# A change to a kernel

A Trainium2 kernel in raw Bass. Each change is traced through the code before it is run; then its result is given, and at the end why.

## The inputs

From the reference program:

~~~python
kernel_name = 'mk_prb_d1_jaxref_r8_66ae17'
_drawn_inputs = setup_inputs
def setup_inputs(seed: int=0):
    np.random.seed(seed)
    _w = jnp.asarray
    def _L0_attn_setup():
        import jax, jax.numpy as jnp
        import numpy as np
        HIDDEN = 256
        HEADS = 16
        HEAD_DIM = HIDDEN // HEADS
        NEG = -10000000000.0
        key = jax.random.key(seed)
        k1, k2, k3 = jax.random.split(key, 3)
        x = jax.random.normal(k1, (2, 256, HIDDEN), dtype=jnp.float32)
        w_qkv = jax.random.normal(k2, (HIDDEN, 3 * HIDDEN), dtype=jnp.float32) / np.sqrt(HIDDEN)
        w_out = jax.random.normal(k3, (HIDDEN, HIDDEN), dtype=jnp.float32) / np.sqrt(HIDDEN)
        return {'x': x, 'w_qkv': w_qkv, 'w_out': w_out}
    _L0_attn_in = _L0_attn_setup()
    def _L0_ffn_setup():
        import jax, jax.numpy as jnp
        import numpy as np
        BF16 = jnp.bfloat16
        E4M3 = jnp.float8_e4m3fn
        FEATURES = 256
        HIDDEN = 1024
        B, S = (4, 256)
        def _qdot(x, w, out_dtype=BF16):
            return jnp.dot(x.astype(E4M3), w.astype(E4M3), preferred_element_type=out_dtype)
        key = jax.random.key(seed)
        k1, k2, k3 = jax.random.split(key, 3)
        x = jax.random.normal(k1, (B, S, FEATURES), dtype=BF16)
        w_gating = jax.random.normal(k2, (2, FEATURES, HIDDEN), dtype=jnp.float32) / np.sqrt(FEATURES)
        w_linear = jax.random.normal(k3, (HIDDEN, FEATURES), dtype=jnp.float32) / np.sqrt(HIDDEN)
        return {'x': x, 'w_gating': w_gating, 'w_linear': w_linear}
    _L0_ffn_in = _L0_ffn_setup()
    _d = {'L0_attn_x': _L0_attn_in['x'], 'L0_attn_w_qkv': _L0_attn_in['w_qkv'], 'L0_attn_w_out': _L0_attn_in['w_out'], 'L0_ffn_w_gating': _L0_ffn_in['w_gating'], 'L0_ffn_w_linear': _L0_ffn_in['w_linear']}
    _x0 = _d['L0_attn_x']
    _d['L0_attn_x'] = jax.random.normal(jax.random.fold_in(jax.random.key(seed), 1), (16, 256, 256), dtype=_x0.dtype)
    del _x0
    return _d
def setup_inputs(seed=0):
    import zlib
    import numpy as np
    out = dict(_drawn_inputs(seed))
    spreads = {}
    factors = {}
    for name, (base, spread) in spreads.items():
        noise = np.random.default_rng([zlib.crc32(name.encode()), seed]).standard_normal(out[name].shape)
        drawn = base * np.exp(spread * noise) if base else spread * noise
        out[name] = jnp.asarray(drawn.astype(out[name].dtype))
    for name, factor in factors.items():
        out[name] = (out[name] * factor).astype(out[name].dtype)
    return out
~~~

## The kernel

This version passes the check below. Parts that the changes do not touch are left out, as marked.

~~~python
from contextlib import ExitStack
import concourse.bass as bass
from concourse import mybir
F32 = mybir.dt.float32
F32R = mybir.dt.float32r
BF16 = mybir.dt.bfloat16
FP8 = mybir.dt.float8e4
ALU = mybir.AluOpType
ACT = mybir.ActivationFunctionType
AXIS_X = mybir.AxisListType.X
P = 128
EPS = 1e-5
MASKED = -1e30
def attention_ffn(nc, x, w_qkv, w_out, w_gating, w_linear, out):
    B, S, D = x.shape
    H = 16
    DH = D // H
    HID = w_linear.shape[0]
    KD = D // P
    TILES = B * S // P
    CT = 4
    C = CT * P
    CHUNKS = TILES // CT
# ... lines 24 to 30 stand in the diff
    ROW = P // 2 - 1
    WARM_UP = 30
    Q_SCALE = DH ** -0.5
    QLO, QHI, KHI, KLO = range(4)
    x_tiles = x.rearrange("b (t p) d -> p (b t) d", p=P)
    out_tiles = out.rearrange("b (t p) d -> b p t d", p=P)
    xt_store = nc.dram_tensor("xt_store", (B, P, 2 * KD, S), F32, kind="Internal").ap()
    ctx = ExitStack()
    with ctx:
        def sb(name, shape, dt):
            return ctx.enter_context(nc.sbuf_tensor(name, shape, dt))
        def sem(name):
            return ctx.enter_context(nc.semaphore(name))
        xres = sb("xres", [P, TILES, D], F32)
        stack = [sb(f"stack{i}", [P, PAIRS, 2, S], F32R) for i in range(NB)]
        arena = sb("arena", [P, UNITS, 2, 512], F32)
        wg_raw = arena[:, :, :, :].rearrange("p n e b -> p (n e b)")[:, 0:2 * KD * HID].rearrange("p (g k n) -> p g k n", g=2, k=KD)
        wl_raw = arena[:, :, :, :].rearrange("p n e b -> p (n e b)")[:, 2 * KD * HID:2 * KD * HID + J * D].rearrange("p (j n) -> p j n", j=J)
        w_raw = sb("w_raw", [P, KD, 4 * D], F32)
        wq_part = sb("wq_part", [P, 2, KD, 4 * D], F32R)
        wg8 = sb("wg8", [P, 2, KD, HID], FP8)
        wl8 = sb("wl8", [P, J, D], FP8)
        xn = sb("xn", [P, CT, D], F32)
# ... lines 54 to 57 left out
        ffn = sb("ffn", [P, 2, 2, D], BF16)
        stats = sb("stats", [P, CT, 6], F32)
        mean_var = sb("mean_var", [P, CT, 2], F32)
        var_eps = sb("var_eps", [P, CT], F32)
        rstd = sb("rstd", [P, CT], F32)
        minus_half = sb("minus_half", [P, CT], F32)
        ident = sb("ident", [P, P], F32)
        zeros = sb("zeros", [2 * DH, S], F32)
        causal = sb("causal", [P, QT, P], BF16)
        masked = sb("masked", [P, 3, 512], BF16)
        xs = [sb(f"xs{i}", [P, 2, KD, S], F32R) for i in range(2)]
# ... lines 69 to 79 stand in the diff
        max_ps, exp_ps, pv_ps, misc = ps[:, 0:3, :], ps[:, 3:5, :], ps[:, 5, :], ps[:, 6:8, :]
        down_ps = [misc[:, 0, :], misc[:, 1, :]]
        x0_in = [sem(f"x0_in{i}") for i in range(2)]
        x_in = [sem(f"x_in{i}") for i in range(CHUNKS - 1)]
        wg_in = [sem(f"wg_in{i}") for i in range(2)]
        wl_in, wq_in = sem("wl_in"), sem("wq_in")
        wg_cast = [sem(f"wg_cast{i}") for i in range(2)]
        wl_cast, wq_scaled, wq_hi_done, wq_split = sem("wl_cast"), sem("wq_scaled"), sem("wq_hi_done"), sem("wq_split")
        const_step, consts = sem("const_step"), sem("consts")
        stats_step, stats_done, eps_added, rstd_done, xn_done = sem("stats_step"), sem("stats_done"), sem("eps_added"), sem("rstd_done"), sem("xn_done")
        xt_ready, xt_hi, x8_done, xt_lo, xt_stored = sem("xt_ready"), sem("xt_hi"), sem("x8_done"), sem("xt_lo"), sem("xt_stored")
        gate_ready, up_ready, gelu_done, act_done = sem("gate_ready"), sem("up_ready"), sem("gelu_done"), sem("act_done")
        down_ready, ffn_done, residual_done = sem("down_ready"), sem("ffn_done"), sem("residual_done")
        xs_in = [sem(f"xs_in{i}") for i in range(2)]
        qk_ready = [sem(f"qk_ready{i}") for i in range(2)]
        qk_hi = [sem(f"qk_hi{i}") for i in range(2)]
        qk_lo = [sem(f"qk_lo{i}") for i in range(2)]
        v_ones, stack_zero, stack_ones = sem("v_ones"), sem("stack_zero"), sem("stack_ones")
# ... lines 98 to 109 stand in the diff
            for c in range(CHUNKS):
                step(c, c < CHUNKS - 1, c < CHUNKS - 2)
                if c >= CHUNKS - 3 and c < CHUNKS - 1:
                    project(c - CHUNKS + 3)
        def at(c, n):
            return isinstance(c, int) and c == n
        def by_head(w, which):
            return w.rearrange("p (g j u d) -> p g u d j", g=2, u=2, d=DH) if which < 2 else w
        def by_row(w, which):
            return w.rearrange("p (g u d j) -> p g u d j", g=2, u=2, d=DH) if which < 2 else w
        def settled(eng):
            eng.nop(nofuse=True)
        def has(b):
            return 0 <= b < B
        @block.sync
        def _(sp):
            def load_x(c, n, done):
                sp.dma_start(xres[:, c * CT:(c + n) * CT, :], x_tiles[:, c * CT:(c + n) * CT, :]).then_inc(done, 16)
            for i in range(2):
                half = slice(i * CT // 2, (i + 1) * CT // 2)
                sp.dma_start(xres[:, half, :], x_tiles[:, half, :]).then_inc(x0_in[i], 16)
# ... lines 131 to 137 left out
            sp.dma_start(wl_raw, w_linear.rearrange("(j p) n -> p j n", p=P)).then_inc(wl_in, 16)
# ... lines 139 to 148 left out
            sp.dma_start(w_raw[:, :, 3 * D:4 * D], w_out.rearrange("(k p) n -> p k n", p=P)).then_inc(wq_in, 16)
            load_x(4, 1, x_in[3])
            for c in range(1, CHUNKS - 3):
# ... lines 152 to 154 left out
                if c == 1:
                    sp.wait_ge(v_ones, 4)
                sp.dma_start(stack[c - 1][3:P:4, :, :, :].rearrange("p j a s -> p (j a) s").bitcast(F32),
                             zeros[:, :].unsqueeze(1).broadcast_to([2 * DH, 2 * PAIRS, S])).then_inc(stack_zero, 16)
            sp.wait_ge(stack_zero, 16 * NB)
# ... lines 160 to 163 left out
            def load_xs(b):
                if b >= 2:
                    sp.wait_ge(v_ready, b - 1)
                if b == 2:
                    sp.wait_ge(xt_stored, 16 * (B - 4))
                if b == 3:
                    sp.wait_ge(xt_stored, 16 * B)
                sp.dma_start(xs[b % 2][:, :, :, :].rearrange("p a k s -> p (a k) s").bitcast(F32),
                             xt_store[b]).then_inc(xs_in[b % 2], 16)
            def fill_stack(b, g):
                sp.wait_ge(qk_lo[g], b + 1)
                if b >= NB:
                    sp.wait_ge(exp_ready, UNITS * (b - NB) + 3 * (g + 1))
                half = slice(4 * g, 4 * g + 4)
# ... lines 178 to 186 stand in the diff
            sp.wait_ge(xt_stored, 16 * (B - 6))
            load_xs(0)
            load_xs(1)
            store_xt(CHUNKS - 3)
            for g in range(2):
                fill_stack(0, g)
            store_xt(CHUNKS - 2)
            load_xs(2)
            sp.wait_ge(stack_ones, 16 * NB)
# ... lines 196 to 212 stand in the diff
        def _(pool):
            chain = [0]
            def link(ins):
                chain[0] += 1
                ins.then_inc(const_step, 1)
                pool.wait_ge(const_step, chain[0])
            nc.gpsimd.memset(minus_half[:], -0.5)
            nc.gpsimd.memset(ident[:], 0.0)
            link(nc.gpsimd.memset(causal[:], 0.0))
            link(nc.gpsimd.affine_select(ident[:], ident[:], pattern=[[1, P]], compare_op=ALU.not_equal, fill=1.0,
                                         base=0, channel_multiplier=-1))
            nc.gpsimd.affine_select(causal[:, 1, :], causal[:, 1, :], pattern=[[-1, P]], compare_op=ALU.is_ge,
                                    fill=MASKED, base=0, channel_multiplier=1).then_inc(consts, 1)
            def find_rstd(c):
                pool.wait_ge(stats_done, c + 1)
                settled(pool)
                nc.gpsimd.tensor_scalar(var_eps[:], mean_var[:, :, 1], EPS, None, ALU.add).then_inc(eps_added, 1)
# ... lines 230 to 233 left out
            def step(c, has_next, has_stats):
                if has_stats:
                    find_rstd(c + 2)
                for i in range(2):
                    pool.wait_ge(ffn_done, 2 * c + i + 1)
                    t = c * CT + 2 * i
                    nc.gpsimd.tensor_tensor(xres[:, bass.ds(t, 2), :], xres[:, bass.ds(t, 2), :], ffn[:, i],
                                            ALU.add).then_inc(residual_done, 1)
                if at(c, 1):
                    pool.wait_ge(wq_in, 32)
# ... lines 244 to 259 stand in the diff
                return xres[:, bass.ds(c * CT + i, 1), :].rearrange("p a d -> p (a d)")
            def find_stats(c, i):
                if at(c, 0) and i % 2 == 0:
                    dve.wait_ge(x0_in[i // 2], 16)
                elif i == 0:
# ... lines 265 to 268 left out
            def aggregate(c):
                dve.wait_ge(stats_step, c + 1)
                settled(dve)
                for i in range(CT):
                    last = nc.vector.bn_aggr(mean_var[:, i, :], stats[:, i, :])
                last.then_inc(stats_done, 1)
            def normalize(c, i):
                if i == 0:
                    dve.wait_ge(rstd_done, c + 1)
                    if not at(c, 0):
                        dve.wait_ge(xt_ready, KD * c)
# ... lines 280 to 283 left out
            def split_xt(c):
                for k in range(KD):
                    dve.wait_ge(xt_hi, KD * c + k + 1)
                    nc.vector.tensor_tensor(xt_part[:, 1, k, :], xt_ps[k][:], xt_part[:, 0, k, :].bitcast(F32),
                                            ALU.subtract).then_inc(xt_lo, 1)
# ... lines 289 to 304 left out
            def split_wq(i):
                cols = slice(i * D, (i + 1) * D)
                dve.wait_ge(wq_hi_done, i + 1)
                for k in range(KD):
                    last = nc.vector.tensor_tensor(by_row(wq_part[:, 1, k, cols], i), by_head(w_raw[:, k, cols], i),
                                                   by_row(wq_part[:, 0, k, cols].bitcast(F32), i), ALU.subtract)
                last.then_inc(wq_split, 1)
            def step(c, has_next, has_stats):
                for j in range(J):
# ... lines 314 to 316 left out
                    nc.vector.tensor_tensor(act8[:, j, :], up_ps[j % 2][:], gate[:, j % 2, :], ALU.mult, saturate=False).then_inc(act_done, 1)
# ... lines 318 to 322 left out
                    for i in range(CT):
                        find_stats(c + 2, i)
                if has_next:
                    split_xt(c + 1)
                if has_stats:
# ... lines 328 to 402 stand in the diff
                for k in range(KD):
                    act.wait_ge(xt_ready, KD * c + k + 1)
                    settled(act)
                    nc.scalar.copy(x8[:, k, :], xt_ps[k][:], saturate=False).then_inc(x8_done, 1)
                if c >= 1:
                    act.wait_ge(xt_stored, 16 * (C // S) * c)
                for k in range(KD):
                    nc.scalar.copy(xt_part[:, 0, k, :], xt_ps[k][:]).then_inc(xt_hi, 1)
            evacuate_xt(0)
            def step(c, has_next, has_stats):
                for j in range(J):
# ... lines 414 to 417 left out
                    if at(c, 0) and j == 1:
                        half = slice(HID // 2, HID)
                        act.wait_ge(wg_in[1], 16)
                        nc.scalar.copy(wg8[:, 0, :, half], wg_raw[:, 0, :, half], saturate=False).then_inc(wg_cast[1], 1)
                    if at(c, 0) and j >= J // 2:
                        rows = slice(2 * j - J, 2 * j - J + 2)
                        act.wait_ge(wl_in, 16)
                        nc.scalar.copy(wl8[:, rows, :], wl_raw[:, rows, :], saturate=False).then_inc(wl_cast, 1)
                    if 2 <= c <= 5 and j == 4:
                        if c == 2:
                            act.wait_ge(wq_scaled, 1)
                        cols = slice((c - 2) * D, (c - 1) * D)
                        for k in range(KD):
                            last = nc.scalar.copy(by_row(wq_part[:, 0, k, cols], c - 2), by_head(w_raw[:, k, cols], c - 2))
                        last.then_inc(wq_hi_done, 1)
                if has_next:
                    evacuate_xt(c + 1)
                for i in range(2):
                    act.wait_ge(down_ready, 2 * c + i + 1)
# ... lines 437 to 447 stand in the diff
                    act.wait_ge(v_ones, 3)
# ... lines 449 to 496 stand in the diff
                pe.wait_ge(xn_done, c + 1)
                for k in range(KD):
                    if c >= 1:
                        pe.wait_ge(xt_lo, KD * (c - 1) + k + 1)
                    for i in range(CT):
                        last = nc.tensor.transpose(xt_ps[k][:, i * P:(i + 1) * P], xn[:, i, k * P:(k + 1) * P], ident[:])
                    last.then_inc(xt_ready, 1)
            pe.wait_ge(consts, 1)
            def keep_warm(n):
                for i in range(n):
                    nc.tensor.transpose(gate_ps[1][:, 0:P], ident[:], ident[:])
# ... lines 508 to 511 left out
            def step(c, has_next, has_stats):
                started = c >= 1
                pe.wait_ge(x8_done, KD * (c + 1))
                for j in range(J):
# ... lines 516 to 520 left out
                    for k in range(KD):
                        last = nc.tensor.matmul(gate_ps[j % 2][:], wg8[:, 0, k, j * P:(j + 1) * P], x8[:, k, :],
                                                start=(k == 0), stop=(k == KD - 1))
                    last.then_inc(gate_ready, 1)
# ... lines 525 to 527 left out
                    for k in range(KD):
                        last = nc.tensor.matmul(up_ps[j % 2][:], wg8[:, 1, k, j * P:(j + 1) * P], x8[:, k, :],
                                                start=(k == 0), stop=(k == KD - 1))
                    last.then_inc(up_ready, 1)
                if has_next:
                    transpose_x(c + 1)
                if not started:
# ... lines 535 to 541 stand in the diff
                    for t in range(2):
                        for j in range(J):
                            tok = (2 * i + t) * P
                            if i == t == 0 and j in (0, J - 1):
                                pe.wait_ge(act_done, J * c + (J - 1 if j == 0 else J))
                                settled(pe)
                            last = nc.tensor.matmul(down_ps[i][:, t * D:(t + 1) * D], act8[:, j, tok:tok + P], wl8[:, j, :],
                                                    start=(j == 0), stop=(j == J - 1))
                    last.then_inc(down_ready, 1)
            TERMS = [(a, z, kt) for a, z in ((0, 0), (0, 1), (1, 0)) for kt in range(KD)]
            def project_qk(b, u):
                if u == 0:
                    pe.wait_ge(xs_in[b % 2], 16 * (b // 2 + 1))
# ... lines 555 to 561 stand in the diff
                for t in range(QT):
                    for i, (a, z, kt) in enumerate(TERMS):
                        last = nc.tensor.matmul(misc[:, 0, t * D:(t + 1) * D], xs[b % 2][:, z, kt, t * P:(t + 1) * P],
                                                wq_part[:, a, kt, 2 * D:3 * D], start=(i == 0), stop=(i == len(TERMS) - 1))
                last.then_inc(v_ready, 1)
# ... lines 567 to 578 stand in the diff
                st = stack[b % NB]
                if n % 3 == 0:
                    pe.wait_ge(stacked[n // 3], 48 * (b + 1))
                if 2 * unit - 1 >= 1:
                    pe.wait_ge(max_done, 2 * unit - 1)
                heads, qt = (4, 0) if n % 3 == 0 else (2, 1)
                width = 512 // heads
                j0 = n // 3 * 4 + (n % 3 - 1) * 2 if qt else n // 3 * 4
                for i in range(heads):
                    for u in range(2):
                        rows = slice(64 * u, 64 * u + ROW)
                        last = nc.tensor.matmul(max_ps[:, (2 * unit + u) % 3, i * width:(i + 1) * width],
                                                st[rows, j0 + i, 0, qt * P:(qt + 1) * P], st[rows, j0 + i, 1, 0:width],
                                                start=True, stop=True)
                last.then_inc(max_ready, 1)
# ... lines 594 to 601 stand in the diff
                width = 512 // heads
                j0 = n // 3 * 4 if kt else n // 3 * 4 + (n % 3 - 1) * 2
                for i in range(heads):
                    for u in range(2):
                        rows = slice(64 * u, 64 * u + ROW + 1)
                        last = nc.tensor.matmul(exp_ps[:, u, i * width:(i + 1) * width],
# ... lines 608 to 715 stand in the diff
    import numpy as _np
    import concourse.bacc as _bacc
    from concourse import mybir as _mybir
    from concourse.bass_utils import run_bass_kernel_spmd as _run
# ... lines 720 to 732 left out
~~~

## The check

Each version is built for the chip and then run in the instruction-level simulator with its race detector on. The run must end, and the outputs must be finite and agree with the reference within bounds. A version can fail by a data race, a semaphore race, a deadlock, NaN or inf, wrong values, a read of memory that it has not written, or a refusal by the build. The simulator fills memory that was never written with NaN and refuses most reads of bytes that still belong to an earlier tile.

## Change 1, to the kernel above

~~~diff
--- before.py
+++ after.py
@@ -24,7 +24,6 @@
     J = HID // P
     QT = S // P
     HG = 4
-    G = H // HG
     PAIRS = H // 2
     UNITS = 6
     NB = 4
@@ -69,11 +68,13 @@
         qk_part = sb("qk_part", [P, 2, 4, S], F32R)
         v_aug = [sb(f"v_aug{i}", [P, QT, H, 2 * DH], F32) for i in range(3)]
         row_max = sb("row_max", [P, 2, QT, H], F32)
-        neg_max = sb("neg_max", [H, S], F32R)
-        o_raw = w_raw[:, 1, :].rearrange("p (g s) -> p g s", g=G)
+        neg_max = [sb(f"neg_max{i}", [PAIRS, S], F32R) for i in range(2)]
+        qk_raw = w_raw[:, 1, :].rearrange("p (g a s) -> p g a s", g=2, a=2)
         y = [w_raw[:, 0, i * QT * D:(i + 1) * QT * D].rearrange("p (t d) -> p t d", t=QT) for i in range(2)]
-        r_den = sb("r_den", [P, QT, H], F32)
-        o_norm = xn[:, 0:QT, :]
+        r_den = sb("r_den", [P, H], F32)
+        o_by_q = xn[:, 0:2, :].rearrange("p t s -> p (t s)")
+        ot_raw = xn[:, 2:4, :]
+        o_norm = sb("o_norm", [P, S], F32)
         ot_part = xt_part[:, :, :, 0:S]
         ps = ctx.enter_context(nc.psum_tensor("ps", [P, 8, 512], F32))
         gate_ps, up_ps, xt_ps = [ps[:, i, :] for i in (0, 1)], [ps[:, i, :] for i in (2, 3)], [ps[:, i, :] for i in (4, 5)]
@@ -98,12 +99,16 @@
         v_ready, v_done = sem("v_ready"), sem("v_done")
         stacked = [sem(f"stacked{i}") for i in range(2)]
         max_ready, max_done = sem("max_ready"), sem("max_done")
-        maxt_ready, neg_done, neg_in = sem("maxt_ready"), sem("neg_done"), sem("neg_in")
-        exp_ready, exp_done, p_masked = sem("exp_ready"), sem("exp_done"), sem("p_masked")
-        pv_ready, o_raw_done = sem("pv_ready"), sem("o_raw_done")
-        o_ready, den_done, o_norm_done = sem("o_ready"), sem("den_done"), sem("o_norm_done")
-        ot_ready, ot_hi, ot_lo = sem("ot_ready"), sem("ot_hi"), sem("ot_lo")
-        y_ready, y_done = sem("y_ready"), sem("y_done")
+        qk_copied = [sem(f"qk_copied{i}") for i in range(2)]
+        maxt_ready = [sem(f"maxt_ready{i}") for i in range(2)]
+        neg_done = [sem(f"neg_done{i}") for i in range(2)]
+        neg_in = [sem(f"neg_in{i}") for i in range(2)]
+        exp_ready, exp_done = sem("exp_ready"), sem("exp_done")
+        p_masked = [sem(f"p_masked{i}") for i in range(2)]
+        pv_ready, o_by_q_done = sem("pv_ready"), sem("o_by_q_done")
+        den_done, o_norm_done = sem("den_done"), sem("o_norm_done")
+        ot_ready, ot_hi, ot_lo, ot_used = sem("ot_ready"), sem("ot_hi"), sem("ot_lo"), sem("ot_used")
+        y_ready, y_copied, y_done = sem("y_ready"), sem("y_copied"), sem("y_done")
         y_stored = [sem(f"y_stored{i}") for i in range(2)]
         block = ctx.enter_context(nc.Block())
         def ffn_steps(step, project):
@@ -178,9 +183,10 @@
                 for slot, parts in enumerate((slice(QHI, KLO), slice(QHI, KLO + 1, 2), slice(QLO, KLO, 2))):
                     sp.dma_start(stack[b % NB][slot:P:4, half, :, :].bitcast(F32),
                                  qk_part[:, g, parts, :].bitcast(F32)).then_inc(stacked[g], 16)
-            def place_max(b):
-                sp.wait_ge(neg_done, b + 1)
-                sp.dma_start(stack[b % NB][ROW:P:64, :, 0, :].bitcast(F32), neg_max[:, :].bitcast(F32)).then_inc(neg_in, 16)
+            def place_max(b, c):
+                sp.wait_ge(neg_done[c], b + 1)
+                sp.dma_start(stack[b % NB][ROW:P:64, 4 * c:4 * c + 4, 0, :].bitcast(F32),
+                             neg_max[c][:, :].bitcast(F32)).then_inc(neg_in[c], 16)
             def store_y(b):
                 sp.wait_ge(y_done, b + 1)
                 sp.dma_start(out_tiles[b], y[b % 2][:, :, :]).then_inc(y_stored[b % 2], 16)
@@ -196,17 +202,19 @@
             for g in range(2):
                 fill_stack(1, g)
             store_xt(CHUNKS - 1)
-            for s in range(B + 4):
-                if has(s - 1):
-                    place_max(s - 1)
+            for s in range(B + 5):
+                if s >= 2 and has(s):
+                    fill_stack(s, 1)
+                if has(s - 1):
+                    place_max(s - 1, 1)
                 if s >= 1 and has(s + 1):
-                    fill_stack(s + 1, 1)
-                if has(s - 3):
-                    store_y(s - 3)
-                if has(s + 2):
-                    fill_stack(s + 2, 0)
+                    fill_stack(s + 1, 0)
                 if has(s + 3):
                     load_xs(s + 3)
+                if has(s - 4):
+                    store_y(s - 4)
+                if has(s):
+                    place_max(s, 0)
             for i in range(2):
                 sp.wait_ge(y_stored[i], 16 * (B // 2))
         @block.gpsimd
@@ -244,16 +252,48 @@
                     nc.gpsimd.tensor_scalar(w_raw[:, :, 0:D], w_raw[:, :, 0:D], Q_SCALE, None, ALU.mult).then_inc(wq_scaled, 1)
             nc.gpsimd.memset(zeros[:, :], 0.0).then_inc(v_ones, 1)
             nc.gpsimd.memset(v_aug[2][:, :, :, :], 1.0).then_inc(v_ones, 1)
-            ffn_steps(step, lambda b: None)
+            def split_qk(b, g):
+                pool.wait_ge(qk_hi[g], b + 1)
+                nc.gpsimd.tensor_tensor(qk_part[:, g, QLO:KLO + 1:3, :], qk_raw[:, g, :, :], qk_part[:, g, QHI:KLO, :].bitcast(F32),
+                                        ALU.subtract).then_inc(qk_lo[g], 1)
+            def first_batches(b):
+                for g in range(2):
+                    split_qk(b, g)
+            ffn_steps(step, first_batches)
             def mask(b, n):
                 pool.wait_ge(exp_done, UNITS * b + n + 1)
                 width = P if n % 3 == 0 else 2 * P
                 diag = arena[:, n, :, :].rearrange("p e (h q) -> p (e h) q", q=width)[:, :, 0:P]
                 nc.gpsimd.affine_select(diag, diag, pattern=[[0, 1024 // width], [1, P]], compare_op=ALU.is_ge, fill=0.0,
-                                        base=0, channel_multiplier=-1).then_inc(p_masked, 1)
-            for b in range(B):
-                for n in range(UNITS):
-                    mask(b, n)
+                                        base=0, channel_multiplier=-1).then_inc(p_masked[n // 3], 1)
+            def split_ot(b, c):
+                pool.wait_ge(ot_hi, 2 * b + c + 1)
+                nc.gpsimd.tensor_tensor(ot_part[:, 1, c, :], ot_raw[:, c, :], ot_part[:, 0, c, :].bitcast(F32),
+                                        ALU.subtract).then_inc(ot_lo, 1)
+            def add_x(b):
+                pool.wait_ge(y_copied, b + 1)
+                nc.gpsimd.tensor_tensor(y[b % 2][:, :, :], y[b % 2][:, :, :], xres[:, b * QT:(b + 1) * QT, :], ALU.add).then_inc(y_done, 1)
+            for s in range(B + 5):
+                if has(s - 2):
+                    mask(s - 2, 5)
+                if has(s - 3):
+                    split_ot(s - 3, 1)
+                if s >= 1 and has(s + 1):
+                    split_qk(s + 1, 0)
+                if has(s - 1):
+                    mask(s - 1, 1)
+                    mask(s - 1, 2)
+                if has(s - 4):
+                    add_x(s - 4)
+                if s >= 1 and has(s + 1):
+                    split_qk(s + 1, 1)
+                if has(s - 1):
+                    mask(s - 1, 3)
+                    mask(s - 1, 4)
+                if has(s - 2):
+                    split_ot(s - 2, 0)
+                if has(s):
+                    mask(s, 0)
         @block.vector
         def _(dve):
             def tile(c, i):
@@ -328,75 +368,59 @@
                     aggregate(c + 2)
                 if 2 <= c <= 5:
                     split_wq(c - 2)
-            def split_qk(b, u):
-                dve.wait_ge(qk_hi[u], b + 1)
-                nc.vector.tensor_tensor(qk_part[:, u, QLO:KLO + 1:3, :], misc[:, 1 - u, :].rearrange("p (a s) -> p a s", a=2),
-                                        qk_part[:, u, QHI:KLO, :].bitcast(F32), ALU.subtract).then_inc(qk_lo[u], 1)
-            def first_batches(b):
-                for g in range(2):
-                    split_qk(b, g)
-            ffn_steps(step, first_batches)
+            ffn_steps(step, lambda b: None)
             def find_max(b, n):
                 dve.wait_ge(max_ready, UNITS * b + n + 1)
+                if n == 0 and b >= 2:
+                    dve.wait_ge(maxt_ready[1], b - 1)
                 heads, qt = (4, 0) if n % 3 == 0 else (2, 1)
                 width = 512 // heads
                 j0 = n // 3 * 4 + (n % 3 - 1) * 2 if qt else n // 3 * 4
                 for u in range(2):
                     place = (2 * (UNITS * b + n) + u) % 3
                     for i in range(heads):
-                        col = PAIRS * u + j0 + i
+                        col = PAIRS * (n // 3) + 4 * u + j0 % 4 + i
                         last = nc.vector.tensor_tensor_reduce(
                             masked[:, place, i * width:(i + 1) * width], max_ps[:, place, i * width:(i + 1) * width],
                             causal[:, 1 - qt:2, :].rearrange("p a k -> p (a k)"), 1.0, -3e38,
                             ALU.add, ALU.max, row_max[:, b % 2, qt, col:col + 1])
                     last.then_inc(max_done, 1)
-            def negate_max(b):
-                dve.wait_ge(maxt_ready, b + 1)
+            def o_to_rows(b, c):
+                dve.wait_ge(pv_ready, 2 * b + c + 1)
+                nc.vector.transpose(o_by_q, pv_ps).then_inc(o_by_q_done, 1)
+            def normalize_o(b, c):
+                done = 2 * b + c + 1
+                o = o_by_q.rearrange("p (k e) -> p k e", e=2 * DH)
+                dve.wait_ge(o_by_q_done, done)
+                nc.vector.reciprocal(r_den[:, :], o[:, :, DH]).then_inc(den_done, 1)
+                dve.wait_ge(den_done, done)
+                nc.vector.tensor_tensor(o_norm[:, :].rearrange("p (k u d) -> p u k d", u=2, d=DH),
+                                        o.rearrange("p (u k) e -> p u k e", u=2)[:, :, :, 0:DH],
+                                        r_den[:, :].rearrange("p (u k) -> p u k", u=2).unsqueeze(3).broadcast_to([P, 2, S // 32, DH]),
+                                        ALU.mult).then_inc(o_norm_done, 1)
+                dve.wait_ge(o_norm_done, done)
                 if b >= 1:
-                    dve.wait_ge(neg_in, 16 * b)
-                nc.vector.tensor_scalar(neg_max[:, :], misc[0:H, 0, 0:S], -1.0, None, ALU.mult).then_inc(neg_done, 1)
-            def normalize_o(b):
-                o_ps = misc[:, :, :].rearrange("p t (h e) -> p t h e", h=H)
-                dve.wait_ge(o_ready, b + 1)
-                nc.vector.reciprocal(r_den[:], o_ps[:, :, :, DH]).then_inc(den_done, 1)
-                dve.wait_ge(den_done, b + 1)
-                nc.vector.tensor_tensor(o_norm[:, :, :].rearrange("p t (h d) -> p (t h) d", h=H),
-                                        misc[:, :, :].rearrange("p t (h e) -> p (t h) e", h=H)[:, :, 0:DH],
-                                        r_den[:, :, :].rearrange("p t h -> p (t h)").unsqueeze(2).broadcast_to([P, QT * H, DH]),
-                                        ALU.mult).then_inc(o_norm_done, 1)
-            def split_ot(b):
-                dve.wait_ge(ot_hi, b + 1)
-                nc.vector.tensor_tensor(ot_part[:, 1], misc[:, 1, :].rearrange("p (c s) -> p c s", c=KD),
-                                        ot_part[:, 0].bitcast(F32), ALU.subtract).then_inc(ot_lo, 1)
-            def add_y(b):
-                dve.wait_ge(y_ready, b + 1)
-                if b >= 2:
-                    dve.wait_ge(y_stored[b % 2], 16 * (b // 2))
-                nc.vector.tensor_tensor(y[b % 2][:, :, :], misc[:, 1, :].rearrange("p (t d) -> p t d", t=QT),
-                                        xres[:, b * QT:(b + 1) * QT, :], ALU.add).then_inc(y_done, 1)
-            for s in range(B + 4):
-                if has(s - 3):
-                    split_ot(s - 3)
+                    dve.wait_ge(ot_lo, done - 2)
+                nc.vector.transpose(ot_raw[:, c, :], o_norm[:, :]).then_inc(ot_ready, 1)
+            for s in range(B + 3):
                 if has(s - 1):
                     find_max(s - 1, 5)
-                if s >= 1 and has(s + 1):
-                    split_qk(s + 1, 1)
-                if has(s - 3):
-                    add_y(s - 3)
-                if has(s - 1):
-                    negate_max(s - 1)
+                if has(s - 2):
+                    o_to_rows(s - 2, 0)
                 if has(s):
                     find_max(s, 0)
                     find_max(s, 1)
-                if has(s + 2):
-                    split_qk(s + 2, 0)
+                if has(s - 2):
+                    normalize_o(s - 2, 0)
                 if has(s):
                     find_max(s, 2)
+                if has(s - 2):
+                    o_to_rows(s - 2, 1)
+                if has(s):
                     find_max(s, 3)
+                    find_max(s, 4)
                 if has(s - 2):
-                    normalize_o(s - 2)
-                if has(s):
-                    find_max(s, 4)
+                    normalize_o(s - 2, 1)
         @block.scalar
         def _(act):
             def evacuate_xt(c):
@@ -437,11 +461,16 @@
                     if c >= 1:
                         act.wait_ge(residual_done, 2 * c + i - 1)
                     nc.scalar.copy(ffn[:, i], down_ps[i].rearrange("p (t d) -> p t d", t=2)).then_inc(ffn_done, 1)
-            def evacuate_qk(b, u):
-                act.wait_ge(qk_ready[u], b + 1)
+            def copy_qk(b, g):
+                act.wait_ge(qk_ready[g], b + 1)
                 if b >= 1:
-                    act.wait_ge(stacked[u], 48 * b)
-                nc.scalar.copy(qk_part[:, u, QHI:KLO, :], misc[:, 1 - u, :].rearrange("p (a s) -> p a s", a=2)).then_inc(qk_hi[u], 1)
+                    act.wait_ge(qk_lo[g], b)
+                nc.scalar.copy(qk_raw[:, g, :, :], misc[:, 1, :].rearrange("p (a s) -> p a s", a=2)).then_inc(qk_copied[g], 1)
+            def round_qk(b, g):
+                act.wait_ge(qk_copied[g], b + 1)
+                if b >= 1:
+                    act.wait_ge(stacked[g], 48 * b)
+                nc.scalar.copy(qk_part[:, g, QHI:KLO, :], qk_raw[:, g, :, :]).then_inc(qk_hi[g], 1)
             def evacuate_v(b):
                 act.wait_ge(v_ready, b + 1)
                 if b < 3:
@@ -449,48 +478,68 @@
                 else:
                     act.wait_ge(pv_ready, 2 * (b - 2))
                 nc.scalar.copy(v_aug[b % 3][:, :, :, 0:DH], misc[:, 0, :].rearrange("p (t h d) -> p t h d", t=QT, h=H)).then_inc(v_done, 1)
-            def save_o(b, u):
-                act.wait_ge(pv_ready, 2 * b + u + 1)
+            def negate_max(b, c):
+                act.wait_ge(maxt_ready[c], b + 1)
                 if b >= 1:
-                    act.wait_ge(o_ready, b)
-                nc.scalar.copy(o_raw[:, 2 * u:2 * u + 2, :], pv_ps.rearrange("p (g s) -> p g s", g=2)).then_inc(o_raw_done, 1)
+                    act.wait_ge(neg_in[c], 16 * b)
+                nc.scalar.mul(neg_max[c][:, :], misc[0:PAIRS, 1 - c, 0:S], -1.0).then_inc(neg_done[c], 1)
             def exponent(b, n):
                 act.wait_ge(exp_ready, UNITS * b + n + 1)
                 if b >= 1 and n % 3 == 0:
                     act.wait_ge(pv_ready, 2 * (b - 1) + n // 3 + 1)
                 nc.scalar.activation(arena[:, n, :, :], exp_ps, ACT.Exp).then_inc(exp_done, 1)
-            def round_ot(b):
-                act.wait_ge(ot_ready, b + 1)
+            def round_ot(b, c):
+                act.wait_ge(ot_ready, 2 * b + c + 1)
                 if b == 0:
                     act.wait_ge(xt_stored, 16 * B)
-                nc.scalar.copy(ot_part[:, 0], misc[:, 1, :].rearrange("p (c s) -> p c s", c=KD)).then_inc(ot_hi, 1)
+                else:
+                    act.wait_ge(ot_used, 2 * b + c - 1)
+                nc.scalar.copy(ot_part[:, 0, c, :], ot_raw[:, c, :]).then_inc(ot_hi, 1)
+            def copy_y(b):
+                act.wait_ge(y_ready, b + 1)
+                if b >= 2:
+                    act.wait_ge(y_stored[b % 2], 16 * (b // 2))
+                nc.scalar.copy(y[b % 2][:, :, :], misc[:, 0, :].rearrange("p (t d) -> p t d", t=QT)).then_inc(y_copied, 1)
             def first_batches(b):
-                for g in range(2):
-                    evacuate_qk(b, g)
+                copy_qk(b, 0)
+                round_qk(b, 0)
                 if b == 0:
                     evacuate_v(0)
+                copy_qk(b, 1)
+                round_qk(b, 1)
             ffn_steps(step, first_batches)
             for s in range(B + 4):
+                if has(s - 1):
+                    negate_max(s - 1, 1)
+                    exponent(s - 1, 1)
                 if has(s - 3):
-                    round_ot(s - 3)
+                    round_ot(s - 3, 1)
                 if s >= 1 and has(s + 1):
-                    evacuate_qk(s + 1, 1)
-                if has(s - 2):
-                    exponent(s - 2, 3)
-                    save_o(s - 2, 0)
-                    exponent(s - 2, 4)
-                    exponent(s - 2, 5)
-                if has(s + 2):
-                    evacuate_qk(s + 2, 0)
-                if has(s - 1):
-                    exponent(s - 1, 0)
+                    copy_qk(s + 1, 1)
+                if has(s - 1):
+                    exponent(s - 1, 2)
                 if has(s + 1):
                     evacuate_v(s + 1)
+                if has(s - 1):
+                    exponent(s - 1, 3)
+                if has(s):
+                    negate_max(s, 0)
                 if has(s - 2):
-                    save_o(s - 2, 1)
-                if has(s - 1):
-                    exponent(s - 1, 1)
-                    exponent(s - 1, 2)
+                    round_ot(s - 2, 0)
+                if has(s - 1):
+                    exponent(s - 1, 4)
+                if s >= 1 and has(s + 1):
+                    round_qk(s + 1, 1)
+                if has(s - 1):
+                    exponent(s - 1, 5)
+                if has(s - 3):
+                    copy_y(s - 3)
+                if has(s + 2):
+                    copy_qk(s + 2, 0)
+                if has(s):
+                    exponent(s, 0)
+                if has(s + 2):
+                    round_qk(s + 2, 0)
         @block.tensor
         def _(pe):
             def transpose_x(c):
@@ -535,7 +584,7 @@
                     pe.wait_ge(wl_cast, J // 2)
                 for i in range(2):
                     if c >= CHUNKS - 2:
-                        pe.wait_ge(*((v_done, 1) if i == 0 and c == CHUNKS - 2 else (qk_lo[1 - i], c - CHUNKS + 3)))
+                        pe.wait_ge(*((qk_copied[1], c - CHUNKS + 3) if i == 1 else (v_done, 1) if c == CHUNKS - 2 else (ffn_done, 2 * c - 1)))
                     elif started:
                         pe.wait_ge(ffn_done, 2 * (c - 1) + i + 1)
                         settled(pe)
@@ -555,7 +604,7 @@
                 for s in range(2):
                     col = s * D + u * P
                     for i, (a, z, kt) in enumerate(TERMS):
-                        last = nc.tensor.matmul(misc[:, 1 - u, s * S:(s + 1) * S], wq_part[:, a, kt, col:col + P],
+                        last = nc.tensor.matmul(misc[:, 1, s * S:(s + 1) * S], wq_part[:, a, kt, col:col + P],
                                                 xs[b % 2][:, z, kt, :], start=(i == 0), stop=(i == len(TERMS) - 1))
                 last.then_inc(qk_ready[u], 1)
             def project_v(b):
@@ -567,12 +616,12 @@
             def first_batches(b):
                 if b == 0:
                     pe.wait_ge(wq_split, 4)
-                for g in range(2):
-                    pe.wait_ge(ffn_done, 2 * (CHUNKS - 2 + b) - g)
-                    project_qk(b, g)
+                pe.wait_ge(ffn_done, 2 * (CHUNKS - 2 + b))
+                project_qk(b, 0)
                 if b == 0:
-                    pe.wait_ge(qk_lo[1], 1)
                     project_v(0)
+                pe.wait_ge(qk_copied[0], b + 1)
+                project_qk(b, 1)
             ffn_steps(step, first_batches)
             def max_scores(b, n):
                 unit = UNITS * b + n
@@ -594,8 +643,8 @@
             def exp_scores(b, n):
                 unit = UNITS * b + n
                 st = stack[b % NB]
-                if n == 0:
-                    pe.wait_ge(neg_in, 16 * (b + 1))
+                if n % 3 == 0:
+                    pe.wait_ge(neg_in[n // 3], 16 * (b + 1))
                 if unit >= 1:
                     pe.wait_ge(exp_done, unit)
                 heads, kt = (4, 1) if n % 3 == 0 else (2, 0)
@@ -608,108 +657,90 @@
                                                 st[rows, j0 + i, 1, kt * P:(kt + 1) * P], st[rows, j0 + i, 0, kt * P:S],
                                                 start=True, stop=True)
                 last.then_inc(exp_ready, 1)
-            def times_v(b, g):
+            def times_v(b, c):
                 va = v_aug[b % 3]
-                n1, n0 = g // 2 * 3, g // 2 * 3 + 1 + g % 2
-                pe.wait_ge(p_masked, UNITS * b + n0 + 1)
-                if g == 0:
+                pe.wait_ge(p_masked[c], 3 * (b + 1))
+                if c == 0:
                     pe.wait_ge(v_done, b + 1)
-                if g % 2 == 0 and 2 * b + g // 2 >= 1:
-                    pe.wait_ge(o_raw_done, 2 * b + g // 2)
-                at = (g % 2) * S
-                for kt in range(QT):
-                    for i in range(HG):
-                        j, u = i // 2, i % 2
-                        if kt == 0:
-                            cols = arena[:, n0, u, j * S:(j + 1) * S]
-                        else:
-                            cols = arena[:, n1, u, (2 * (g % 2) + j) * P:(2 * (g % 2) + j + 1) * P]
-                        last = nc.tensor.matmul(pv_ps[32 * i:32 * i + 32, at + kt * P:at + S], va[:, kt, HG * g + i, :], cols,
-                                                start=(kt == 0), stop=(kt == QT - 1), tile_position=(0, 32 * i),
+                if 2 * b + c >= 1:
+                    pe.wait_ge(o_by_q_done, 2 * b + c)
+                for u in range(2):
+                    for kt in range(QT):
+                        for i in range(HG):
+                            if kt == 0:
+                                cols = arena[:, 3 * c + 1 + i // 2, u, i % 2 * S:(i % 2 + 1) * S]
+                            else:
+                                cols = arena[:, 3 * c, u, i * P:(i + 1) * P]
+                            last = nc.tensor.matmul(pv_ps[32 * i:32 * i + 32, u * S + kt * P:(u + 1) * S],
+                                                    va[:, kt, 2 * (HG * c + i) + u, :], cols,
+                                                    start=(kt == 0), stop=(kt == QT - 1), tile_position=(0, 32 * i),
+                                                    skip_group_check=True)
+                last.then_inc(pv_ready, 1)
+            def transpose_max(b, c):
+                pe.wait_ge(max_done, 2 * UNITS * b + UNITS * (c + 1))
+                for t in range(QT):
+                    last = nc.tensor.transpose(misc[0:PAIRS, 1 - c, t * P:(t + 1) * P],
+                                               row_max[:, b % 2, t, PAIRS * c:PAIRS * (c + 1)], ident[:])
+                last.then_inc(maxt_ready[c], 1)
+            def project_out(b, c):
+                pe.wait_ge(ot_lo, 2 * b + c + 1)
+                for t in range(QT):
+                    for i, (a, z) in enumerate(((0, 0), (0, 1), (1, 0))):
+                        last = nc.tensor.matmul(misc[:, 0, t * D:(t + 1) * D], ot_part[:, z, c, t * P:(t + 1) * P],
+                                                wq_part[:, a, c, 3 * D:4 * D], start=(c == 0 and i == 0), stop=(c == 1 and i == 2),
                                                 skip_group_check=True)
-                if g % 2 == 1:
-                    last.then_inc(pv_ready, 1)
-            def transpose_max(b):
-                pe.wait_ge(max_done, 2 * UNITS * (b + 1))
-                for t in range(QT):
-                    last = nc.tensor.transpose(misc[0:H, 0, t * P:(t + 1) * P], row_max[:, b % 2, t, :], ident[:])
-                last.then_inc(maxt_ready, 1)
-            def transpose_o(b):
-                pe.wait_ge(o_raw_done, 2 * (b + 1))
-                for t in range(QT):
-                    for g in range(G):
-                        last = nc.tensor.transpose(misc[:, t, g * P:(g + 1) * P], o_raw[:, g, t * P:(t + 1) * P], ident[:])
-                last.then_inc(o_ready, 1)
-            def transpose_back(b):
-                pe.wait_ge(o_norm_done, b + 1)
-                for c in range(KD):
-                    for t in range(QT):
-                        last = nc.tensor.transpose(misc[:, 1, c * S + t * P:c * S + (t + 1) * P],
-                                                   o_norm[:, t, c * P:(c + 1) * P], ident[:])
-                last.then_inc(ot_ready, 1)
-            def project_out(b):
-                pe.wait_ge(ot_lo, b + 1)
-                for t in range(QT):
-                    for i, (a, z, c) in enumerate(TERMS):
-                        last = nc.tensor.matmul(misc[:, 1, t * D:(t + 1) * D], ot_part[:, z, c, t * P:(t + 1) * P],
-                                                wq_part[:, a, c, 3 * D:4 * D], start=(i == 0), stop=(i == len(TERMS) - 1))
-                last.then_inc(y_ready, 1)
+                last.then_inc(ot_used, 1)
+                if c == 1:
+                    pe.nop(nofuse=True).then_inc(y_ready, 1)
             pe.wait_ge(act_done, J * CHUNKS)
             for s in range(B + 4):
                 if has(s - 1):
-                    max_scores(s - 1, 4)
-                if has(s - 2):
-                    times_v(s - 2, 0)
-                if has(s - 3):
-                    transpose_back(s - 3)
+                    exp_scores(s - 1, 0)
+                if has(s):
+                    max_scores(s, 0)
+                if has(s - 1):
+                    pe.wait_ge(*((y_copied, s - 3) if s >= 4 else (v_done, s + 1)))
+                    transpose_max(s - 1, 1)
                 if s >= 1 and has(s + 1):
-                    pe.wait_ge(*((o_norm_done, s - 2) if s >= 3 else (v_done, s + 1)))
+                    pe.wait_ge(qk_copied[0], s + 2)
                     project_qk(s + 1, 1)
-                if has(s - 2):
-                    exp_scores(s - 2, 3)
-                if has(s - 1):
-                    max_scores(s - 1, 5)
+                if has(s):
+                    max_scores(s, 1)
+                if has(s - 1):
+                    exp_scores(s - 1, 1)
+                if has(s + 1):
+                    pe.wait_ge(*((neg_done[1], s) if s >= 1 else (ffn_done, 2 * CHUNKS - 1)))
+                    project_v(s + 1)
+                if has(s - 1):
+                    exp_scores(s - 1, 2)
+                if has(s):
+                    max_scores(s, 2)
                 if has(s - 2):
                     times_v(s - 2, 1)
+                if has(s - 1):
+                    exp_scores(s - 1, 3)
+                if has(s):
+                    max_scores(s, 3)
+                    pe.wait_ge(*((qk_copied[1], min(s + 2, B)) if s >= 1 else (ffn_done, 2 * CHUNKS)))
+                    transpose_max(s, 0)
                 if has(s - 3):
-                    project_out(s - 3)
-                if has(s - 2):
-                    exp_scores(s - 2, 4)
-                if has(s):
-                    max_scores(s, 0)
-                if has(s - 1):
-                    pe.wait_ge(*((qk_lo[1], s + 2) if has(s + 1) else (o_norm_done, s - 2)))
-                    transpose_max(s - 1)
+                    pe.wait_ge(*((v_done, s + 2) if has(s + 1) else (neg_done[1], s) if has(s - 1) else (y_copied, s - 3)))
+                    project_out(s - 3, 0)
+                if has(s - 1):
+                    exp_scores(s - 1, 4)
+                if has(s):
+                    max_scores(s, 4)
+                if has(s - 3):
+                    project_out(s - 3, 1)
                 if has(s + 2):
-                    pe.wait_ge(*((y_done, s - 2) if s >= 3 else (qk_lo[0], s + 2) if s >= 1 else (ffn_done, 2 * CHUNKS)))
+                    pe.wait_ge(neg_done[0], s + 1)
                     project_qk(s + 2, 0)
-                if has(s - 2):
-                    exp_scores(s - 2, 5)
-                if has(s):
-                    max_scores(s, 1)
-                if has(s + 1):
-                    pe.wait_ge(*((neg_done, s) if s >= 1 else (ffn_done, 2 * CHUNKS - 1)))
-                    project_v(s + 1)
-                if has(s):
-                    max_scores(s, 2)
-                if has(s - 1):
-                    exp_scores(s - 1, 0)
-                if has(s - 2):
-                    times_v(s - 2, 2)
-                    times_v(s - 2, 3)
-                if has(s):
-                    max_scores(s, 3)
-                if has(s - 1):
-                    exp_scores(s - 1, 1)
-                if has(s - 2):
-                    pe.wait_ge(*((v_done, s + 2) if has(s + 1) else (neg_done, s) if has(s - 1) else (o_norm_done, s - 2)))
-                    if has(s + 2):
-                        pe.wait_ge(qk_lo[0], s + 3)
-                    elif s >= 3:
-                        pe.wait_ge(y_done, s - 2)
-                    transpose_o(s - 2)
-                if has(s - 1):
-                    exp_scores(s - 1, 2)
+                if has(s - 1):
+                    exp_scores(s - 1, 5)
+                if has(s):
+                    max_scores(s, 5)
+                if has(s - 1):
+                    times_v(s - 1, 0)
 _INS = ["L0_attn_x", "L0_attn_w_qkv", "L0_attn_w_out", "L0_ffn_w_gating", "L0_ffn_w_linear"]
 _OUTS = [((16, 256, 256), "float32")]
 def kernel(**inputs):
~~~

### Trace

1. Hunks in order. Constants: B=16, S=D=256, DH=16, KD=QT=2, CHUNKS=8, PAIRS=8.
- Hunk 1: `G` is removed.
- Hunk 2: `neg_max` becomes two [8,256] tiles; `qk_raw` aliases `w_raw[:,1,:]`; `r_den` is [P,16]; `o_by_q`, `ot_raw` alias `xn`; `o_norm` is new.
- Hunk 3: new or split semaphores `qk_copied`, `maxt_ready`, `neg_done`, `neg_in`, `p_masked`, `o_by_q_done`, `ot_used`, `y_copied`.
- Hunks 4-5 (SP): `place_max(b,c)` per half; loop reordered.
- Hunk 6 (Pool): gains `split_qk`, `split_ot`, `add_x`, all on SBUF.
- Hunk 7 (DVE): new `col`, `o_to_rows`, `normalize_o` with DVE transposes.
- Hunks 8-9 (ACT): `copy_qk`, `round_qk`, `negate_max`, `round_ot`, `copy_y`.
- Hunks 10-12 (PE): waits before the down matmuls; `project_qk` always into `misc[:,1]` (bank 7); `first_batches`.
- Hunks 13-14 (PE): `neg_in` per half; `times_v`, `transpose_max`, `project_out` per half into bank 6; `y_ready` moved to a nop.

2. `project_out` accumulation. Does the c=0 partial sum survive until c=1? `start=(c == 0 and i == 0)` sits inside `for t`. For c=0, t=0, i=0 starts on bank 6 columns 0:256; t=1, i=0 starts again on columns 256:512 of the same bank, all four quadrants. The Trainium skill, "PSUM — Partial Sum Buffer", states that a first matmul clears the written-bits of the whole 2 KiB bank on the quadrants it writes, and a later matmul without the flag overwrites where the bit is clear. After c=0, bits are set only on 256:512. In `project_out(b,1)`, t=0, i=0 has `start=False` and overwrites columns 0:256. The first 128 tokens of each batch lose the contribution of heads 0-7. `skip_group_check=True` is passed on these matmuls. The values are finite and wrong on every schedule. The old code finished group t=0 before t=1 started.

3. `y_ready`. The lines are `last.then_inc(ot_used, 1)` and then `pe.nop(nofuse=True).then_inc(y_ready, 1)`. The same page warns that a nop is a sequencer instruction and can fire while the matmul is still in flight, so it is no completion signal. The reader is `copy_y(b)`: `act.wait_ge(y_ready, b + 1)`, then a read of `misc[:, 0, :]`. Does another ACT wait order the read after the matmuls? `project_out(b,1)` runs at PE step s=b+3, and `copy_y(b)` at ACT step s=b+3.

4. Testing that question for b=0, s=3. PE order: `project_out(0,1)`, nop, `project_qk(5,0)`, `exp_scores(2,5)`. ACT order: `exponent(2,5)`, then `copy_y(0)`. `exponent(2,5)` waits `exp_ready >= 18`, incremented by the last matmul of `exp_scores(2,5)`. The Trainium skill, "TensorE: Matmul & The Clock Gate", states matmuls start and end in program order. So that wait covers `project_out(0,1)`. The cover holds while `has(s - 1)`, that is s<=16, b<=13.

5. Last trips. For b=14 (s=17), `has(16)` is false and no `exponent` runs. ACT does `round_ot(14,1)` (waits `ot_used >= 28`, which is `project_out(13,1)`), `round_ot(15,0)` (waits `ot_used >= 29`, which is `project_out(14,0)`), then `copy_y(14)`. `project_out(14,1)` is increment 30. The `y_stored[0] >= 112` wait concerns batch 12. For b=15 (s=18), `round_ot(15,1)` waits `ot_used >= 30`; `project_out(15,1)` is increment 32. In both trips only the nop stands between the TensorE writes to bank 6 and the ScalarE read of bank 6. That is an unordered write and read of the same PSUM bytes.

6. Bank 7 in the FFN tail. `first_batches(0)` after step 5 waits `ffn_done >= 12`, covering both down banks. `project_qk(0,1)` waits `qk_copied[0] >= 1`. Step 6: i=0 waits `v_done >= 1`, i=1 waits `qk_copied[1] >= 1`. Step 7: i=0 waits `ffn_done >= 13`, i=1 waits `qk_copied[1] >= 2`. ACT reaches `copy_qk(0,1)` after `round_qk(0,0)` and `evacuate_v(0)`, matching PE order. These waits close it.

7. `qk_raw` and `y` over `w_raw`. The last readers of `w_raw` are `split_wq`; PE waits `wq_split >= 4` before `project_qk(0,0)`, and `copy_qk` waits `qk_ready`. Reuse: `copy_qk(b,g)` waits `qk_lo[g] >= b`, and that increment follows `qk_hi[g]`, hence `round_qk(b-1,g)`. `round_qk` waits `stacked[g] >= 48*b` before rewriting `qk_part`, and Pool's write follows through `qk_hi`. Ordered.

8. Banks 6 and 7 in steady state. Bank 6 per step: `transpose_max(s-1,1)` after `y_copied >= s-3`; `project_v(s+1)` after `neg_done[1] >= s`; `project_out(s-3,0)` after `v_done >= s+2`. At s=16 the last wait is `neg_done[1] >= 16`, at s=17 `y_copied >= 14`. Bank 7: `project_qk(s+1,1)` after `qk_copied[0] >= s+2`; `transpose_max(s,0)` after `qk_copied[1] >= min(s+2,16)`; `project_qk(s+2,0)` after `neg_done[0] >= s+1`. Each writer waits for the previous reader. No start lands in bank 6 between the halves, so step 2 depends only on the t loop.

9. Indices. For n=4, u=1, i=1: j0=4, `col` = 8+4+0+1 = 13, half 1, row 5 of `neg_max[1]`. `place_max` writes partitions 63 and 127, pairs 4..7, so row 5 goes to u=1, pair 5. Consistent. `times_v` head `2*(4c+i)+u` lands at partitions 32i, columns u*256. The DVE transpose works on 32×32 blocks, giving `o[:, k, e]` with k=(u, 8 blocks) and e=16 the denominator. `o_norm` packs (k,u,d), and transposing back gives row 32i+16u+d, the head order of `w_out`. Correct.

10. `o_by_q`, `r_den`, `ot_raw`. `o_to_rows(b,1)` follows the `o_norm_done` wait of `normalize_o(b,0)`. `ot_raw[:,c]` is rewritten after `ot_lo >= done-2`, which covers both `round_ot` and `split_ot`. `times_v` waits `o_by_q_done >= 2b+c`. `row_max` reuse waits `maxt_ready[1] >= b-1`. Counts agree.

11. Deadlock, first trips. PE s=0: `max_scores(0,*)`, `project_v(1)`, `transpose_max(0,0)`, `project_qk(2,0)` needing `xs_in[0]` from `load_xs(2)` in the prologue. SP s=0: `load_xs(3)` needs `v_ready >= 2` from `project_v(1)`, then `place_max(0,0)`. PE s=1: `exp_scores(0,0)` needs `neg_in[0] >= 16`, satisfied. `exp_scores(0,1)` needs ACT `exponent(0,0)` from s=0. `round_qk(2,1)` needs `stacked[1] >= 96`, from the prologue. At s=2, `max_scores(2,0)` needs `fill_stack(2,0)`, issued at SP s=1. `fill_stack(s+1,0)` at SP s=3 needs `exp_ready >= 3`, long past. No cycle appears in these trips. Several waits at lines 516-527 are left out and are not guessed at.

12. Weighing. Two faults stand. Step 2 gives wrong values for certain, but they show only in the comparison after the run ends. Step 5 is an unordered PSUM access for batches 14 and 15, independent of timing in the semaphore graph, and it occurs during the run. How the detector treats an increment on a nop, the Trainium skill does not say. The forecast is that the race on bank 6 between `project_out(14,1)` and `copy_y(14)` stops the run first, with wrong values as the outcome otherwise.

Verdict before the run: it fails with a data race (chance of passing: 2 in 100).

### Result

The version failed with a data race.

~~~text
PsumBankConflict: PSUM bank conflict (core 0): Activation READ(ps) and the earlier PE WRITE(ps) both use PSUM bank 6, partitions 0-31, and nothing orders them: the earlier instruction is PE instruction #2974 and engine Activation is only synchronized with PE instructions through #2968.
Prior Instruction I-7019 :  PE Matmult out=[dt.float32@ps_set+3328:[[4096, 128], [1, 256]]] in=[dt.float32r@wq_part_set+3840:[[4096, 128], [1, 256]], dt.float32r@xt_part_set+640:[[2048, 128], [1, 128]]] start_tensor_calc=False stop_tensor_calc=True tile_size=(128, 128) tile_position=(0, 0)  update:S[ot_used]++1
Current Instruction I-3178 : ACT TensorCopy wait:S[y_stored0]>=112 out=[dt.float32@w_raw_set:[[2048, 128], [1, 512]]] in=[dt.float32@ps_set+3072:[[4096, 128], [1, 512]]]  update:S[y_copied]++1
~~~

## Trying a fix

Step 5, b=14: `y_stored0>=112` identifies `copy_y(14)`, and PE #2974 is the last matmul of `project_out(14,1)`; Activation knows only #2968. The repair waits on that matmul's own `ot_used`, replacing the nop. Step 2's second `start` in bank 6 is mended too.

~~~diff
--- before.py
+++ after.py
@@ -109,5 +109,5 @@
         den_done, o_norm_done = sem("den_done"), sem("o_norm_done")
         ot_ready, ot_hi, ot_lo, ot_used = sem("ot_ready"), sem("ot_hi"), sem("ot_lo"), sem("ot_used")
-        y_ready, y_copied, y_done = sem("y_ready"), sem("y_copied"), sem("y_done")
+        y_copied, y_done = sem("y_copied"), sem("y_done")
         y_stored = [sem(f"y_stored{i}") for i in range(2)]
         block = ctx.enter_context(nc.Block())
@@ -497,5 +497,5 @@
                 nc.scalar.copy(ot_part[:, 0, c, :], ot_raw[:, c, :]).then_inc(ot_hi, 1)
             def copy_y(b):
-                act.wait_ge(y_ready, b + 1)
+                act.wait_ge(ot_used, 2 * b + 2)
                 if b >= 2:
                     act.wait_ge(y_stored[b % 2], 16 * (b // 2))
@@ -688,9 +688,7 @@
                     for i, (a, z) in enumerate(((0, 0), (0, 1), (1, 0))):
                         last = nc.tensor.matmul(misc[:, 0, t * D:(t + 1) * D], ot_part[:, z, c, t * P:(t + 1) * P],
-                                                wq_part[:, a, c, 3 * D:4 * D], start=(c == 0 and i == 0), stop=(c == 1 and i == 2),
+                                                wq_part[:, a, c, 3 * D:4 * D], start=(c == 0 and t == 0 and i == 0), stop=(c == 1 and i == 2),
                                                 skip_group_check=True)
                 last.then_inc(ot_used, 1)
-                if c == 1:
-                    pe.nop(nofuse=True).then_inc(y_ready, 1)
             pe.wait_ge(act_done, J * CHUNKS)
             for s in range(B + 4):
~~~

`project_out(b,1)` makes increment 2b+2 of `ot_used`, so `copy_y(b)` follows every write of both halves. One start clears bank 6; the t=1 half then overwrites on clear bits, and c=1 adds to both column ranges. The wait sits where the old one sat, so no cycle is added. The remaining risk is a value fault that the race hid, or trouble in batch 15; both look small. Chance of passing: 90 in 100.

The patched version passed the check.

It was not run on a chip. The pass confirms both edits together: the wait on `ot_used` and the single start. Neither was run alone, so the wrong values of step 2 were never seen in a run. The patch cures both faults. It takes away no overlap that the code could rely on, since the increment sits on the last matmul that `copy_y(b)` has to follow anyway.

## Why change 1 failed

The rule for the race comes from the Trainium skill, "PSUM — Partial Sum Buffer": a nop runs on the sequencer once earlier matmuls are dispatched, so its increment does not signal their completion. Before the change, `last.then_inc(y_ready, 1)` put the increment on the last matmul itself. On a chip the same page describes harm: a collision error or wrong reads.

The rule for the second fault is on the same page: a start clears the written-bits of the whole bank on its quadrants, so two open groups there cannot both use one. Before the change, the group of t=0 was complete before the start of t=1, so clearing its bits did no harm.

The trace in hindsight. Steps 3 to 5 decided the failure: they found the nop increment, the cover by `exponent(s - 1, 5)` through b=13, and the gap from b=14 on.

The result settles the doubt of step 12: the detector does not count the nop's increment as ordering the matmuls. Step 11 left the waits in omitted lines unchecked; the patched version shows that they cause no hang in the simulator. In step 1 the words "into bank 6" hold for `project_out` alone: `times_v` writes `pv_ps`, which is bank 5, and `transpose_max` writes bank 7 for half 0 and bank 6 for half 1.

To carry over. When a reader on another engine must follow a matmul group, check that one of its waits counts, directly or through an engine that has itself waited for it, an increment on the last matmul of the group, on a later matmul or on a drain, and not only one on a trailing nop. Trace the last trips of the pipelined loop, where `has` guards drop the neighbouring waits that covered the reader earlier. When an accumulation is split or groups share a bank, check that no start falls in the same bank and quadrants while a group begun there still has matmuls to come.
